# A change to a kernel

A Trainium2 kernel in raw Bass. Each change is traced through the code before it is run; then its result is given, and at the end why.

## The inputs

From the reference program:

~~~python
kernel_name = 'mk_sandwich_d1_jaxref_r8_7fdab2'
_drawn_inputs = setup_inputs
def setup_inputs(seed: int=0):
    np.random.seed(seed)
    _w = jnp.asarray
    def _L0_attn_setup():
        import jax, jax.numpy as jnp
        import numpy as np
        B, T, C, R = (8, 128, 128, 64)
        EPS = 1e-05
        key = jax.random.key(seed)
        ks = jax.random.split(key, 8)
        x = jax.random.normal(ks[0], (B, T, C), dtype=jnp.float32)
        W_attn = jax.random.normal(ks[1], (3 * C, C), dtype=jnp.float32) * 0.02
        W_proj = jax.random.normal(ks[2], (C, C), dtype=jnp.float32) * 0.02
        lora_attn_A = jax.random.normal(ks[3], (C, R), dtype=jnp.float32) * 0.02
        lora_attn_B = jax.random.normal(ks[4], (R, 3 * C), dtype=jnp.float32) * 0.02
        lora_proj_A = jax.random.normal(ks[5], (C, R), dtype=jnp.float32) * 0.02
        lora_proj_B = jax.random.normal(ks[6], (R, C), dtype=jnp.float32) * 0.02
        bn_gamma = jnp.ones((3 * C,), dtype=jnp.float32)
        bn_beta = jnp.zeros((3 * C,), dtype=jnp.float32)
        return {'x': x, 'W_attn': W_attn, 'W_proj': W_proj, 'lora_attn_A': lora_attn_A, 'lora_attn_B': lora_attn_B, 'lora_proj_A': lora_proj_A, 'lora_proj_B': lora_proj_B, 'bn_gamma': bn_gamma, 'bn_beta': bn_beta}
    _L0_attn_in = _L0_attn_setup()
    def _L0_ffn_setup():
        import jax, jax.numpy as jnp
        import numpy as np
        E = 16
        F_C = 2.0
        D = 128
        I = 4 * D
        IS = 2 * D
        B, S = (4, 128)
        key = jax.random.key(seed)
        ks = jax.random.split(key, 8)
        w = 0.02
        return {'hidden_states': jax.random.normal(ks[0], (B, S, D), dtype=jnp.float32), 'gate_w': jax.random.normal(ks[1], (E, D), dtype=jnp.float32) * w, 'Wg': jax.random.normal(ks[2], (E, I, D), dtype=jnp.float32) * w, 'Wu': jax.random.normal(ks[3], (E, I, D), dtype=jnp.float32) * w, 'Wd': jax.random.normal(ks[4], (E, D, I), dtype=jnp.float32) * w, 'Sg': jax.random.normal(ks[5], (IS, D), dtype=jnp.float32) * w, 'Su': jax.random.normal(ks[6], (IS, D), dtype=jnp.float32) * w, 'Sd': jax.random.normal(ks[7], (D, IS), dtype=jnp.float32) * w}
    _L0_ffn_in = _L0_ffn_setup()
    _d = {'L0_attn_x': _L0_attn_in['x'], 'L0_attn_W_attn': _L0_attn_in['W_attn'], 'L0_attn_W_proj': _L0_attn_in['W_proj'], 'L0_attn_lora_attn_A': _L0_attn_in['lora_attn_A'], 'L0_attn_lora_attn_B': _L0_attn_in['lora_attn_B'], 'L0_attn_lora_proj_A': _L0_attn_in['lora_proj_A'], 'L0_attn_lora_proj_B': _L0_attn_in['lora_proj_B'], 'L0_attn_bn_gamma': _L0_attn_in['bn_gamma'], 'L0_attn_bn_beta': _L0_attn_in['bn_beta'], 'L0_ffn_gate_w': _L0_ffn_in['gate_w'], 'L0_ffn_Wg': _L0_ffn_in['Wg'], 'L0_ffn_Wu': _L0_ffn_in['Wu'], 'L0_ffn_Wd': _L0_ffn_in['Wd'], 'L0_ffn_Sg': _L0_ffn_in['Sg'], 'L0_ffn_Su': _L0_ffn_in['Su'], 'L0_ffn_Sd': _L0_ffn_in['Sd']}
    _x0 = _d['L0_attn_x']
    _d['L0_attn_x'] = jax.random.normal(jax.random.fold_in(jax.random.key(seed), 1), (16, 256, 128), dtype=_x0.dtype)
    del _x0
    return _d
def setup_inputs(seed=0):
    import zlib
    import numpy as np
    out = dict(_drawn_inputs(seed))
    spreads = {'L0_attn_bn_gamma': (1.0, 0.2), 'L0_attn_bn_beta': (0.0, 0.1)}
    factors = {}
    for name, (base, spread) in spreads.items():
        noise = np.random.default_rng([zlib.crc32(name.encode()), seed]).standard_normal(out[name].shape)
        drawn = base * np.exp(spread * noise) if base else spread * noise
        out[name] = jnp.asarray(drawn.astype(out[name].dtype))
    for name, factor in factors.items():
        out[name] = (out[name] * factor).astype(out[name].dtype)
    return out
~~~

## The kernel

This version passes the check below. Parts that the changes do not touch are left out, as marked.

~~~python
from contextlib import ExitStack
import concourse.bass as bass
from concourse import mybir
F32 = mybir.dt.float32
BF16 = mybir.dt.bfloat16
F16 = mybir.dt.float16
I32 = mybir.dt.int32
ALU = mybir.AluOpType
ACT = mybir.ActivationFunctionType
AX = mybir.AxisListType.X
P = 128
EPS = 1e-5
MASKED = -1.0e30
ds = bass.ds
def pipeline(eng, body, steps, lo, hi, turn=2):
    for n in range(lo):
        body(n // turn, n % turn)
    with eng.Fori(lo // turn, hi // turn) as h:
        for k in range(turn):
            body(h, k)
    for n in range(hi, steps):
        body(n // turn, n % turn)
def stage(h, k, behind, count, turn=2):
    n = turn * h + k - behind
    if isinstance(n, int) and not 0 <= n < count:
        return None
    return n, h + (k - behind) // turn, (k - behind) % turn
def need(eng, semaphore, value):
    if not isinstance(value, int) or value > 0:
        eng.wait_ge(semaphore, value)
def build(nc, x, low_rank_in, attn_w_in, ffn_w_in, w_experts, out):
    TOK = x.shape[0]
    D = x.shape[1]
    NT = TOK // P
    B = TOK // 256
    R = low_rank_in.shape[0]
    E = w_experts.shape[0]
    CAP = TOK * 2 // E
    NS = CAP // P
    IC = w_experts.shape[2] // (3 * P)
    GU = 2 * IC * P
    SC = (ffn_w_in.shape[1] - E) // (3 * P)
    NG = TOK // 512
    NCH = TOK // P
    ROW = D + E
    DIGITS = 15
    FOUR_BIT = 21
    LEFT = (2 * DIGITS - 2 - FOUR_BIT) // 2 + 1
    UPPER = DIGITS - 8
    SIGNED = 3
    UP64 = 2.0 ** 64
    SCALE = float(D) ** -0.5
    W_UP = 64.0
    XB, OB, AHEAD, LOOKED = 5, 4, 5, 5
    assert D == P and CAP == 512 and E * 8 == P and NCH * E == 512 and NG * 2 == DIGITS + 1
    table = nc.dram_tensor("token_table", [TOK, ROW], F32, kind="Internal").ap()
    SHARES = ((0, 1), (2, 3), (4, 5), (6,), (7,), (8, 9), (10, 11), (12,), (14,), (13, 15))
    LAG = 5
    NPL = len(SHARES)
    planes = [nc.dram_tensor(f"ffn_plane{m}", [TOK, D], F32, kind="Internal").ap() for m in range(NPL)]
    def plane_of(n):
        return [m for m in range(NPL) if n in SHARES[m]][0]
    def opens(n):
        return n == SHARES[plane_of(n)][0]
    def written_before(n):
        share = SHARES[plane_of(n)]
        return share[share.index(n) - 1]
    def closing(m):
        return SHARES[m][-1]
    with ExitStack() as ctx:
        def sb(name, shape, dt=F32):
            return ctx.enter_context(nc.sbuf_tensor(name, shape, dt))
        def sem(name):
            return ctx.enter_context(nc.semaphore(name))
        bank = [ctx.enter_context(nc.psum_tensor(f"bank{i}", [P, 512], F32)) for i in range(8)]
        x_sb = sb("x_sb", [P, NT, D])
        xT = sb("xT", [P, TOK])
        ident = sb("ident", [P, P])
# ... lines 79 to 81 left out
        before = sb("before", [P, P], F16)
# ... lines 83 to 194 left out
        hsum = xn[:, :, :, :].rearrange("p g i d -> p (g i d)")[:, 0:TOK].rearrange("p (t d) -> p t d", d=D)
        arrived = [xT[:, :].rearrange("p (t d) -> p t d", d=D),
                   early[:, :, :].rearrange("p c n -> p (c n)").rearrange("p (t d) -> p t d", d=D)]
# ... lines 198 to 202 left out
        weight = sb("weight", [P, E, NS])
# ... lines 204 to 207 left out
        eo = sb("eo", [P, OB, NS, D])
# ... lines 209 to 278 left out
        plane_loaded = [[sem(f"plane_loaded{i}_{seg}") for seg in range(4)] for i in range(2)]
        plane_added = sem("plane_added")
# ... lines 281 to 298 left out
        kept = sem("kept")
# ... lines 300 to 303 left out
        eo_done = sem("eo_done")
        tail_done = sem("tail_done")
        tail_scaled = sem("tail_scaled")
        eo_scaled = sem("eo_scaled")
        scattered = [sem(f"scattered{i}") for i in range(OB)]
# ... lines 309 to 313 left out
        fin_normed = sem("fin_normed")
        fin_ready_pool = sem("fin_ready_pool")
        fin_ready_dve = sem("fin_ready_dve")
        stored = sem("stored")
        PER_MAX, PER_IDX = 2, 3
        PLACES = 4
        EARLY_ZEROS = 2
        FIRST, PER = 12, 3
        SOFT = ((0, 3 * NT // 4), (3 * NT // 4, NT))
        SOFT_STEP = B + 1
        ON_VECTOR = B - 3
        A_STEPS, A_LO, A_HI = B + 7, 8, B - 2
        def expert(n):
            return n if 0 <= n < E else None
        x_v = x.rearrange("(t q) d -> q t d", q=P)
        out_v = out.rearrange("(t q) d -> q t d", q=P)
        planes_v = [a.rearrange("(q t) d -> q t d", q=P) for a in planes]
        table_v = table.rearrange("(t q) r -> q t r", q=P)
        zeros = hid[:, 0, 0:2, :].rearrange("p c n -> p (c n)")
        TAIL = NPL - 3
        xg_flat = xg[:, :, :, :].rearrange("p k t r -> p (k t r)")
        late_place = [a.rearrange("p (t d) -> p t d", d=D)
                      for a in (w_gu[:, 0, :], w_gu[:, 1, :], xg_flat[:, 0:8 * D], xg_flat[:, 8 * D:16 * D])]
        last_place = hid[:, :, :, :].rearrange("p k c n -> p (k c n)").rearrange("p (t d) -> p t d", d=D)
        LAST = ((0, 4), (4, 12), (12, 20), (20, 28), (28, 32))
        LAST_LOADS = ((0, 4), (4, 12), (12, 20), (20, 32))
        ON_POOL = (0, 2, 3, 6, 7, 10)
        KEPT = 3
# ... lines 342 to 346 left out
        OUT_BANK = (5, 7, 5, 7, 1, 2, 3, 4)
        def quarters_of(step):
            mine = [((step - 3) // 4, (step - 3) % 4)] if 3 <= step < 3 + 4 * KEPT else []
            return mine + ([(KEPT, step - 13)] if step in (13, 14) else [])
        def normed(g, i, width):
            return xn[:, ds(g, 1), i, 0:width].rearrange("p a d -> p (a d)")
        block = ctx.enter_context(nc.Block())
        @block.sync
        def _(sp):
# ... lines 356 to 363 left out
            def zero(m, lo, hi):
                rows = planes[m].rearrange("(q r) d -> q (r d)", q=P).rearrange("q (b n) -> q b n", n=1024)
                sp.dma_start(rows[:, lo:hi, :], zeros.unsqueeze(1).to_broadcast([P, hi - lo, 1024])).then_inc(zeroed, 16)
            sp.wait_ge(zeros_set, 1)
            for m in range(EARLY_ZEROS):
                for b in range(2):
                    zero(m, 2 * b, 2 * b + 2)
            def load_now(n, k):
                need(sp, vals_done, n - 1)
                sp.dma_start(xT_now[:, k, :], xT[:, ds(256 * n, 256)]).then_inc(xT_now_loaded[k], 16)
            def body(h, k):
                if s := stage(h, k, -1, B):
                    load_now(s[0], s[2])
                if s := stage(h, k, 4, B):
                    n, _, kk = s
                    sp.wait_ge(xr_ready, n + 1)
                    sp.dma_start(table_v[:, ds(2 * n, 2), 0:D], xr[:, kk, :, :]).then_inc(xr_stored[kk], 16)
                if s := stage(h, k, 5, B):
                    n, _, kk = s
                    sp.wait_ge(xrT_ready, n + 1)
                    sp.dma_start(xT[:, ds(256 * n, 256)], xrT[:, kk, :]).then_inc(xrT_kept[kk], 16)
# ... lines 385 to 395 left out
                    zero(m, 2 * b, 2 * b + 2)
            def load_plane(m):
                n, k = closing(m), m % 2
                sp.wait_ge(scattered[n % OB], 16 * NS * (n // OB + 1))
                for seg in range(4):
                    t = slice(8 * seg, 8 * seg + 8)
                    if m == TAIL + 1:
                        sp.dma_start(late_place[seg], planes_v[m][:, t, :]).then_inc(late_loaded[seg], 16)
                        continue
                    if m >= 2:
                        sp.wait_ge(plane_added, 4 * (m - 2) + seg + 1)
                    sp.dma_start(arrived[k][:, t, :], planes_v[m][:, t, :]).then_inc(plane_loaded[k][seg], 16)
            for e in range(2, E + 1):
                if e < E:
                    sp.wait_ge(gu_hi_ready, e - 1)
                    sp.wait_ge(gu_lo_ready, e - 1)
                    sp.dma_start(w_gu[:, e % 2, :], w_experts[e, :, 0:GU]).then_inc(gu_loaded[e % 2], 16)
                if e > 2:
                    sp.wait_ge(eo_done, e - 2)
                    sp.dma_start(w_down[:, (e - 1) % 2, :], w_experts[e - 1, :, GU:]).then_inc(down_loaded[(e - 1) % 2], 16)
                for m in range(TAIL + 1):
                    if e == closing(m) + LAG + 2:
                        load_plane(m)
            for m in range(TAIL + 1):
                if closing(m) + LAG + 2 > E:
                    load_plane(m)
            sp.wait_ge(gu_hi_ready, E)
            sp.wait_ge(gu_lo_ready, E)
            sp.wait_ge(xg_turned, E)
            sp.wait_ge(kept, E)
            load_plane(TAIL + 1)
            sp.wait_ge(scattered[(E - 1) % OB], 16 * NS * (E // OB))
            for i, (lo, hi) in enumerate(LAST_LOADS):
                sp.dma_start(last_place[:, lo:hi, :], planes_v[NPL - 1][:, lo:hi, :]).then_inc(sum_loaded[i], 16)
            for g in range(NG):
                on_pool = sum(p < 2 * g + 2 for p in ON_POOL)
                sp.wait_ge(fin_ready_pool, on_pool)
                need(sp, fin_ready_dve, 2 * g + 2 - on_pool)
# ... lines 434 to 436 left out
        def _(pool):
            done = [0]
            def step(ins):
                done[0] += 1
                ins.then_inc(consts_step, 1)
                pool.wait_ge(consts_step, done[0])
            def diagonal(tile, value, base, fill_where=ALU.not_equal):
                return nc.gpsimd.affine_select(out=tile, in_=tile, compare_op=fill_where, fill=value, base=base,
                                               pattern=[[-1, tile.shape[-1]]], channel_multiplier=1)
# ... lines 446 to 455 left out
            def first(h, k):
                if s := stage(h, k, 0, NG):
                    g = s[0]
                    pool.wait_ge(ln1_var, g + 1)
                    need(pool, ln1_done_act, 2 * (g - 1))
                    nc.gpsimd.tensor_tensor(rstd[:, k, :], veps[:, k, :], neg_half[:, 0:4],
                                            ALU.pow).then_inc(ln1_rstd, 1)
# ... lines 463 to 535 left out
            def gather(n):
                k = n % XB
                pool.wait_ge(idx_step, PER_IDX * (n + 1))
                if n >= XB:
                    pool.wait_ge(xg_turned, n - XB + 1)
                    pool.wait_ge(kept, n - XB + 1)
                pool.sem_inc(pool_waited, 1)
                for t in range(NS):
                    nc.gpsimd.indirect_dma_start(
                        out=xg[:, k, t, :], out_offset=None, in_=table[:, :],
                        in_offset=bass.IndirectOffsetOnAxis(ap=idx[:, n, t:t + 1], axis=0)).then_inc(gathered[k], 16)
            def scatter(n):
                k = n % OB
                if n == 0:
                    pool.wait_ge(zeroed, 32 * NPL)
                if n % PLACES == 0:
                    pool.wait_ge(places_ready, n // PLACES + 1)
                if not opens(n):
                    w = written_before(n)
                    pool.wait_ge(scattered[w % OB], 16 * NS * (w // OB + 1))
                if n < E - 1:
                    pool.wait_ge(eo_scaled, n + 1)
                pool.sem_inc(pool_waited, 1)
                for t in range(NS):
                    if n == E - 1:
                        pool.wait_ge(tail_scaled, t + 1)
                    nc.gpsimd.indirect_dma_start(
                        out=planes[plane_of(n)][:, :],
                        out_offset=bass.IndirectOffsetOnAxis(ap=place[:, n, t:t + 1], axis=0),
                        in_=eo[:, k, t, :], in_offset=None,
                        compute_op=ALU.bypass if opens(n) else ALU.add).then_inc(scattered[k], 16)
            for b in range(2):
                pool.wait_ge(xr_stored[b], 16 * (B // 2))
            pool.wait_ge(score_stored, 16)
            for n in range(AHEAD):
                gather(n)
            for n in range(E):
                if n + AHEAD < E:
                    gather(n + AHEAD)
                scatter(n)
            def last_shift(n):
                lo, hi = LAST[n]
                pool.wait_ge(fin_var, n + 1)
                nc.gpsimd.tensor_tensor(fin_rstd[:, lo:hi], fin_veps[:, lo:hi], neg_half[:, 0:hi - lo],
                                        ALU.pow).then_inc(fin_pow, 1)
                nc.gpsimd.tensor_scalar(fin_minus[:, lo:hi], fin_mv[:, lo:hi, 0], -1.0, None, ALU.mult).then_inc(fin_pow, 1)
                pool.wait_ge(fin_pow, 2 * n + 2)
                nc.gpsimd.tensor_tensor(fin_less[:, lo:hi], fin_minus[:, lo:hi], fin_rstd[:, lo:hi],
                                        ALU.mult).then_inc(fin_shift, 1)
            def last_adds(n):
                lo, hi = LAST[n]
                for p in range(lo // 2, hi // 2):
                    if p in ON_POOL:
                        pool.wait_ge(fin_normed, 2 * p + 2)
                        t = slice(2 * p, 2 * p + 2)
                        nc.gpsimd.tensor_tensor(x_sb[:, t, :], x_sb[:, t, :], hsum[:, t, :],
                                                ALU.add).then_inc(fin_ready_pool, 1)
# ... lines 593 to 597 left out
        def _(pe):
            pe.wait_ge(consts_ready, 1)
            def prepare(part):
                if part == 0:
                    pe.wait_ge(attn_loaded, 16 * 2)
                    nc.tensor.matmul(bank[3][:, 0:384], ident[:, :], wa[:, :], start=True, stop=False)
                    nc.tensor.matmul(bank[3][:, 0:384], aat[:, :], ab[:, :], start=False, stop=True).then_inc(prep_pe, 1)
                    nc.tensor.matmul(bank[4][:, 0:D], ident[:, :], wp[:, :], start=True, stop=False)
                    nc.tensor.matmul(bank[4][:, 0:D], pat[:, :], pb[:, :], start=False, stop=True).then_inc(prep_pe, 1)
                elif part == 1:
                    pe.wait_ge(prep_act, 2)
# ... lines 609 to 611 left out
                    last.then_inc(prep_pe, 1)
                    nc.tensor.transpose(bank[6][:, 0:P], wmp[:, :], ident[:, :]).then_inc(prep_pe, 1)
                else:
                    pe.wait_ge(prep_act, 4)
# ... lines 616 to 724 left out
            def turn_queries(n):
                need(pe, z_copied, n)
                need(pe, xrT_ready, n - 6)
                nc.tensor.matmul(bank[0][:, 0:256], mix[:, :], xT[:, ds(256 * n, 256)],
                                 start=True, stop=True).then_inc(z_done, 1)
# ... lines 730 to 744 left out
            def out_quarter(g, j):
                pe.wait_ge(sh_hid, SC * (g + 1))
                if j == 0 and 2 <= g <= KEPT:
                    pe.wait_ge(sh_out_copied, g - 1)
                for c in range(SC):
                    last = nc.tensor.matmul(bank[OUT_BANK[g]][:, j * D:(j + 1) * D],
                                            shid_of[g][:, c, j * P:(j + 1) * P], sd[:, c, :],
                                            start=c == 0, stop=c == SC - 1)
                if j == 3:
                    last.then_inc(sh_out_done, 1)
            def out_quarters(g, lo, hi):
                for j in range(lo, hi):
                    out_quarter(g, j)
            def sum_counts(i):
                pe.wait_ge(counted, i + 1)
                if i >= SIGNED:
                    pe.wait_ge(counted_act, i - SIGNED + 1)
                nc.tensor.matmul(bank[6][:, 0:7], same_expert[:, :], count[:, :],
                                 start=True, stop=True).then_inc(counts_summed, 1)
# ... lines 764 to 803 left out
            def look_up(n):
                pe.wait_ge(started_ready, n + 1)
                if n >= 1:
                    pe.wait_ge(idx_step, PER_IDX * n)
                for t in range(NS):
                    last = nc.tensor.matmul(bank[0][:, t * 33:t * 33 + 33], started[:, n % 2, t * P:(t + 1) * P],
                                            rank_steps[:, n, :], start=True, stop=True)
                last.then_inc(looked_up, 1)
            def turn_tokens(n):
                k = n % XB
                pe.wait_ge(gathered[k], 16 * NS * (n // XB + 1))
                if n >= 1:
                    pe.wait_ge(xgT_lo_ready, n)
                for t in range(NS):
                    last = nc.tensor.transpose(bank[1][:, t * P:(t + 1) * P], xg[:, k, t, 0:D], ident[:, :])
                last.then_inc(xg_turned, 1)
            def product(dst, k, c):
                cols = slice(c * P, (c + 1) * P)
                nc.tensor.matmul(dst, w_gu_hi[:, k, cols], xgT_hi[:, k, :], start=True, stop=False)
                nc.tensor.matmul(dst, w_gu_hi[:, k, cols], xgT_lo[:, k, :], start=False, stop=False)
                return nc.tensor.matmul(dst, w_gu_lo[:, k, cols], xgT_hi[:, k, :], start=False, stop=True)
            def gate_up(n, c):
                if c == 0:
                    pe.wait_ge(gu_lo_ready, n + 1)
                    pe.wait_ge(gu_hi_ready, n + 1)
                    pe.wait_ge(xgT_hi_ready, n + 1)
                    pe.wait_ge(xgT_lo_ready, n + 1)
                need(pe, gelu_done, IC * n + c - 1)
                product(bank[2 + c % 2][:, :], n % 2, c).then_inc(gate_done, 1)
                need(pe, hid_done, IC * n + c - 1)
                product(bank[4 + c % 2][:, :], n % 2, IC + c).then_inc(up_done, 1)
            def down(n):
# ... lines 836 to 840 left out
                for t in range(NS):
# ... lines 842 to 845 left out
                    if tail:
                        last.then_inc(tail_done, 1)
                if not tail:
                    last.then_inc(eo_done, 1)
            look_up(0)
            out_quarters(4, 3, 4)
# ... lines 852 to 866 left out
            for n in range(E + 1):
# ... lines 868 to 877 left out
                if n + LOOKED < E:
                    look_up(n + LOOKED)
                if n < E:
                    gate_up(n, 3)
            pe.wait_ge(eo_scaled, E - 1)
            pe.wait_ge(tail_scaled, NS)
            def sum_tail(b):
                if b % 2 == 0:
                    pe.wait_ge(plane_loaded[TAIL % 2][b // 2], 16 * (TAIL // 2 + 1))
                nc.tensor.matmul(bank[b][:, :], ident[:, :], arrived[TAIL % 2][:, 4 * b:4 * b + 4, :],
                                 start=True, stop=False)
            def sum_running(b):
                if b % 2 == 0:
                    pe.wait_ge(plane_added, 4 * (TAIL - 1) + b // 2 + 1)
                nc.tensor.matmul(bank[b][:, :], ident[:, :], hsum[:, 4 * b:4 * b + 4, :], start=False, stop=False)
            def sum_late(b):
                if b % 2 == 0:
                    pe.wait_ge(late_loaded[b // 2], 16)
                nc.tensor.matmul(bank[b][:, :], ident[:, :], late_place[b // 2][:, b % 2 * 4:b % 2 * 4 + 4, :],
                                 start=False, stop=False)
            def sum_last(b):
                for i, (lo, hi) in enumerate(LAST_LOADS):
                    if lo == 4 * b:
                        pe.wait_ge(sum_loaded[i], 16)
                nc.tensor.matmul(bank[b][:, :], ident[:, :], last_place[:, 4 * b:4 * b + 4, :],
                                 start=False, stop=True).then_inc(summed, 1)
            for b in range(8):
                sum_tail(b)
            for b in range(8):
                sum_running(b)
            for b in range(4):
                sum_late(b)
            sum_last(0)
            for b in range(4, 8):
# ... lines 912 to 916 left out
        def _(act):
# ... lines 918 to 920 left out
            def prepare(part):
                if part == 0:
                    act.wait_ge(prep_pe, 2)
                    nc.scalar.activation(wm_raw[:, :], bank[3][:, 0:384], ACT.Copy).then_inc(prep_act, 1)
                    nc.scalar.activation(wmp[:, :], bank[4][:, 0:D], ACT.Copy).then_inc(prep_act, 1)
                elif part == 1:
                    act.wait_ge(prep_pe, 4)
                    nc.scalar.activation(wmT[:, :].rearrange("p (r k) -> p k r", k=3),
                                         bank[5][:, 0:384].rearrange("p (k r) -> p k r", k=3),
                                         ACT.Copy).then_inc(prep_act, 1)
                    nc.scalar.activation(wmpT[:, :], bank[6][:, 0:P], ACT.Copy).then_inc(prep_act, 1)
                else:
                    act.wait_ge(prep_pe, 6)
                    nc.scalar.activation(wn[:, :, :], bank[3][:, 0:384].rearrange("p (k r) -> p k r", k=3),
                                         ACT.Copy).then_inc(prep_act, 1)
                    nc.scalar.activation(p2T_raw[:, :], bank[4][:, 0:D], ACT.Copy).then_inc(prep_act, 1)
            def first_norm(h, k):
                if s := stage(h, k, 0, NG):
# ... lines 939 to 988 left out
            def soft_exponents(p):
                act.wait_ge(soft_dve[p], 2)
                lo, hi = SOFT[p]
                nc.scalar.activation(logit[:, lo:hi, :], logit[:, lo:hi, :], ACT.Exp).then_inc(soft_exp[p], 1)
            def copy_queries(n, k):
                act.wait_ge(z_done, n + 1)
                need(act, scores_done, n - 1)
                nc.scalar.activation(zT[:, k, :], bank[0][:, 0:256], ACT.Identity,
                                     bias=mix_bias[:, 0:1]).then_inc(z_copied, 1)
# ... lines 998 to 1005 left out
            def count_signs(i):
                k = i % 2
                act.wait_ge(search_step, FIRST + PER * i)
                nc.scalar.activation(below[:, :], cand[:, k, 3:4].bitcast(F32), ACT.Copy, scale=UP64).then_inc(below_ready, 1)
                act.wait_ge(below_ready, i - SIGNED + 1)
                nc.scalar.activation(signs[:, :], by_expert[:, :], ACT.Sign, bias=below[:, 0:1],
                                     scale=UP64 * (1.0 - 2.0 ** -24), accum_out=count[:, 2:3]).then_inc(counted_act, 1)
            def shared(g):
                for c in range(SC):
                    if SIGNED <= SC * g + c < DIGITS:
                        count_signs(SC * g + c)
                    act.wait_ge(sh_gate_done, SC * g + c + 1)
                    need(act, sh_hid, SC * (g - 1) + c + 1)
                    nc.scalar.activation(sgelu[:, c, :], bank[1 + c][:, :], ACT.Gelu).then_inc(sh_gelu, 1)
                    act.wait_ge(sh_up_done, SC * g + c + 1)
                    nc.scalar.activation(sup[:, c, :], bank[3 + c][:, :], ACT.Copy).then_inc(sh_up, 1)
                    for of, j in quarters_of(SC * g + c - 1):
                        if j == 3:
                            keep_out(of)
            def keep_out(g):
                act.wait_ge(sh_out_done, g + 1)
                nc.scalar.activation(hsum[:, 4 * g:4 * g + 4, :],
                                     bank[OUT_BANK[g]][:, :].rearrange("p (j d) -> p j d", d=D),
                                     ACT.Copy).then_inc(sh_out_copied, 1)
            for g in range(NG):
                shared(g)
            keep_out(KEPT)
            def weights_hi(n):
                k = n % 2
                act.wait_ge(gu_loaded[k], 16 * (n // 2 + 1))
                need(act, up_done, IC * (n - 1))
                nc.scalar.activation(w_gu_hi[:, k, :], w_gu[:, k, :], ACT.Copy, scale=W_UP).then_inc(gu_hi_ready, 1)
            def tokens_hi(n):
                act.wait_ge(xg_turned, n + 1)
                need(act, up_done, IC * (n - 1))
                nc.scalar.activation(xgT_hi[:, n % 2, :], bank[1][:, :], ACT.Copy).then_inc(xgT_hi_ready, 1)
            def gelus(n, c):
                act.wait_ge(gate_done, IC * n + c + 1)
                need(act, hid_done, IC * n + c - 1)
                nc.scalar.activation(gelu[:, c % 2, :], bank[2 + c % 2][:, :], ACT.Gelu,
                                     scale=1.0 / W_UP).then_inc(gelu_done, 1)
            weights_hi(0)
            act.wait_ge(consts_ready, 3)
            act.wait_ge(rank_pe, 3)
            nc.scalar.activation(rank_steps[:, :, 0:32], bank[0][:, :].rearrange("p (e j) -> p e j", j=32),
                                 ACT.Copy).then_inc(rank_act, 1)
            for g in range(KEPT + 1, NG):
                keep_out(g)
            tokens_hi(0)
            for n in range(E):
                gelus(n, 0)
                if n + 1 < E:
                    weights_hi(n + 1)
                gelus(n, 1)
                if n + 1 < E:
                    tokens_hi(n + 1)
                gelus(n, 2)
                gelus(n, 3)
            for n, (lo, hi) in enumerate(LAST):
                act.wait_ge(fin_shift, n + 1)
                for i in range(lo, hi):
                    nc.scalar.activation(hsum[:, i, :], bank[i // 4][:, i % 4 * D:i % 4 * D + D], ACT.Identity,
                                         bias=fin_less[:, i:i + 1], scale=fin_rstd[:, i:i + 1]).then_inc(fin_normed, 1)
        @block.vector
        def _(dve):
# ... lines 1071 to 1074 left out
            def stats(h, j, k):
# ... lines 1076 to 1087 left out
                dve.wait_ge(ln1_step, 2 + LN1 * (g + 1))
                nc.vector.tensor_scalar(veps[:, k, :], mv[:, k, :, 1], EPS, None, ALU.add).then_inc(ln1_var, 1)
                if before_this:
                    shift_and_norm(g - 1, 1 - k, 1)
            def shift_and_norm(g, k, i):
                if i == 0:
                    dve.wait_ge(ln1_rstd, g + 1)
                    need(dve, ln1_done_act, 2 * (g - 1))
                    nc.vector.scalar_tensor_tensor(out=shiftm[:, k, :], in0=mv[:, k, :, 0], scalar=-1.0,
                                                   in1=rstd[:, k, :], op0=ALU.mult, op1=ALU.mult).then_inc(ln1_shift, 1)
                nc.vector.tensor_scalar(normed(g, i, D), x_sb[:, ds(4 * g + i, 1), :].rearrange("p a d -> p (a d)"),
                                        mv[:, k, i, 0:1], rstd[:, k, i:i + 1], ALU.subtract,
                                        ALU.mult).then_inc(ln1_done, 1)
# ... lines 1101 to 1204 left out
            def soft_less_max(p):
                lo, hi = SOFT[p]
                dve.wait_ge(logits_done, hi // 2)
                lg = bank[(7, 1)[p]][:, 0:(hi - lo) * E].rearrange("p (t e) -> p t e", e=E)
                nc.vector.tensor_reduce(rmax[:, lo:hi], lg, AX, ALU.max).then_inc(soft_dve[p], 1)
                dve.wait_ge(soft_dve[p], 1)
                nc.vector.tensor_tensor(logit[:, lo:hi, :], lg, rmax[:, lo:hi].unsqueeze(2).to_broadcast([P, hi - lo, E]),
                                        ALU.subtract).then_inc(soft_dve[p], 1)
            def soft_sum(p):
                lo, hi = SOFT[p]
                dve.wait_ge(soft_exp[p], 1)
                nc.vector.tensor_reduce(rsum[:, lo:hi], logit[:, lo:hi, :], AX, ALU.add).then_inc(soft_dve[p], 1)
            def soft_scale(p):
                lo, hi = SOFT[p]
                dve.wait_ge(soft_dve[p], 3)
                nc.vector.reciprocal(rinv[:, lo:hi], rsum[:, lo:hi]).then_inc(soft_dve[p], 1)
                dve.wait_ge(soft_dve[p], 4)
                nc.vector.tensor_tensor(score[:, lo:hi, :], logit[:, lo:hi, :],
                                        rinv[:, lo:hi].unsqueeze(2).to_broadcast([P, hi - lo, E]),
                                        ALU.mult).then_inc(soft_dve[p], 1)
# ... lines 1225 to 1297 left out
                def flat(a):
                    return a[:, :, :].rearrange("p e j -> p (e j)")
# ... lines 1300 to 1320 left out
            def start_slots(n):
                if n >= 2:
                    dve.wait_ge(looked_up, n - 1)
                nc.vector.tensor_scalar(started[:, n % 2, :], slot_row[:, :], first_rank[:, n:n + 1], None,
                                        ALU.is_ge).then_inc(started_ready, 1)
            def index(n):
                dve.wait_ge(looked_up, n + 1)
                lk = bank[0][:, 0:NS * 33].rearrange("p (t j) -> p t j", j=33)
                nc.vector.tensor_tensor(passed[:, :, :], lk[:, :, 0:32], slot_col[:, :, :], ALU.is_le).then_inc(idx_step, 1)
                dve.wait_ge(idx_step, PER_IDX * n + 1)
                nc.vector.tensor_reduce(passed_sum[:, :], passed[:, :, :], AX, ALU.add).then_inc(idx_step, 1)
                dve.wait_ge(idx_step, PER_IDX * n + 2)
                nc.vector.scalar_tensor_tensor(out=idx[:, n, :], in0=lk[:, :, 32], scalar=32.0, in1=passed_sum[:, :],
                                               op0=ALU.mult, op1=ALU.add).then_inc(idx_step, 1)
            def places(b):
                of = slice(PLACES * b, PLACES * (b + 1))
                dve.wait_ge(idx_step, PER_IDX * PLACES * (b + 1))
                nc.vector.tensor_scalar(low_part[:, of, :], idx[:, of, :], P - 1, 5, ALU.bitwise_and,
                                        ALU.logical_shift_left).then_inc(place_step, 1)
                dve.wait_ge(place_step, b + 1)
                nc.vector.scalar_tensor_tensor(out=place[:, of, :], in0=idx[:, of, :], scalar=7, in1=low_part[:, of, :],
                                               op0=ALU.logical_shift_right, op1=ALU.bitwise_or).then_inc(places_ready, 1)
            def add_plane(m, seg):
                dve.wait_ge(plane_loaded[m % 2][seg], 16 * (m // 2 + 1))
                if m >= 1:
                    dve.wait_ge(plane_added, 4 * (m - 1) + seg + 1)
                for t in (slice(8 * seg, 8 * seg + 4), slice(8 * seg + 4, 8 * seg + 8)):
                    last = nc.vector.tensor_tensor(hsum[:, t, :], hsum[:, t, :], arrived[m % 2][:, t, :], ALU.add)
                last.then_inc(plane_added, 1)
            def keep_scores(n):
                dve.wait_ge(gathered[n % XB], 16 * NS * (n // XB + 1))
                nc.vector.tensor_scalar(weight[:, n, :].unsqueeze(2), xg[:, n % XB, :, D + n:D + n + 1], 1.0 / W_UP, None,
                                        ALU.mult).then_inc(kept, 1)
            def weights_lo(n):
                k = n % 2
                dve.wait_ge(gu_hi_ready, n + 1)
                need(dve, up_done, IC * (n - 1))
                for cols in (slice(0, GU // 2), slice(GU // 2, GU)):
                    last = nc.vector.scalar_tensor_tensor(out=w_gu_lo[:, k, cols], in0=w_gu[:, k, cols], scalar=W_UP,
                                                          in1=w_gu_hi[:, k, cols], op0=ALU.mult, op1=ALU.subtract)
                last.then_inc(gu_lo_ready, 1)
            def tokens_lo(n):
                k = n % 2
                dve.wait_ge(xgT_hi_ready, n + 1)
                need(dve, up_done, IC * (n - 1))
                nc.vector.tensor_tensor(xgT_lo[:, k, :], bank[1][:, :], xgT_hi[:, k, :],
                                        ALU.subtract).then_inc(xgT_lo_ready, 1)
            def scale_out(n):
                k = n % OB
                if n >= OB:
                    dve.wait_ge(scattered[k], 16 * NS * (n // OB))
                dve.wait_ge(kept, n + 1)
                if n == E - 1:
                    for t in range(NS):
                        dve.wait_ge(tail_done, t + 1)
                        nc.vector.tensor_scalar(eo[:, k, t, :], bank[2 + t][:, 0:D],
                                                weight[:, n, t:t + 1], None, ALU.mult).then_inc(tail_scaled, 1)
                    return
                dve.wait_ge(eo_done, n + 1)
                nc.vector.tensor_tensor(eo[:, k, :, :], bank[6 + n % 2][:, :].rearrange("p (t d) -> p t d", d=D),
                                        weight[:, n, :].unsqueeze(2).to_broadcast([P, NS, D]),
                                        ALU.mult).then_inc(eo_scaled, 1)
            def hidden(n, c):
                if c == 0:
                    need(dve, eo_done, n - 1)
                dve.wait_ge(gelu_done, IC * n + c + 1)
                dve.wait_ge(up_done, IC * n + c + 1)
                nc.vector.tensor_tensor(hid[:, n % 2, c, :], gelu[:, c % 2, :], bank[4 + c % 2][:, :],
                                        ALU.mult).then_inc(hid_done, 1)
            for n in range(2):
                start_slots(n)
            for n in range(LOOKED):
                index(n)
                if n + 2 < LOOKED:
                    start_slots(n + 2)
            places(0)
            weights_lo(0)
            tokens_lo(0)
            keep_scores(0)
            ADDS = {}
            for m in range(TAIL):
                for seg in range(4):
                    at = E if m == TAIL - 1 else closing(m) + LAG + (seg + 2) // 4
                    ADDS.setdefault(at, []).append((m, seg))
            dve.wait_ge(zeroed, 32 * NPL)
            dve.wait_ge(sh_out_copied, NG)
            for n in range(E + 1):
                later = n + LOOKED
                adds = ADDS.get(n, ())
                if n < E:
                    hidden(n, 0)
                if later < E:
                    start_slots(later)
                if n + 1 < E:
                    weights_lo(n + 1)
                if n >= 1:
                    scale_out(n - 1)
                if n < E:
                    hidden(n, 1)
                if n + 1 < E:
                    tokens_lo(n + 1)
                    keep_scores(n + 1)
                if n < E:
                    hidden(n, 2)
                if n == E - 1:
                    hidden(n, 3)
                for m, seg in adds:
                    if seg >= 2 and n < E:
                        add_plane(m, seg)
                if n < E - 1:
                    hidden(n, 3)
                if later < E:
                    index(later)
                    if later % PLACES == PLACES - 1:
                        places(later // PLACES)
                for m, seg in adds:
                    if seg < 2 or n == E:
                        add_plane(m, seg)
            def last_stats(n):
                lo, hi = LAST[n]
                for i in range(lo, hi):
                    if i % 4 == 0:
                        dve.wait_ge(summed, i // 4 + 1)
                    nc.vector.bn_stats(fin_stat[:, i, :], bank[i // 4][:, i % 4 * D:i % 4 * D + D]).then_inc(fin_step, 1)
            def last_var(n):
                lo, hi = LAST[n]
                dve.wait_ge(fin_step, lo + hi)
                for i in range(lo, hi):
                    nc.vector.bn_aggr(fin_mv[:, i, :], fin_stat[:, i, :]).then_inc(fin_step, 1)
                dve.wait_ge(fin_step, 2 * hi)
                nc.vector.tensor_scalar(fin_veps[:, lo:hi], fin_mv[:, lo:hi, 1], EPS, None, ALU.add).then_inc(fin_var, 1)
            def last_add(n):
                lo, hi = LAST[n]
                for p in range(lo // 2, hi // 2):
                    if p not in ON_POOL:
                        dve.wait_ge(fin_normed, 2 * p + 2)
                        t = slice(2 * p, 2 * p + 2)
                        nc.vector.tensor_tensor(x_sb[:, t, :], x_sb[:, t, :], hsum[:, t, :],
                                                ALU.add).then_inc(fin_ready_dve, 1)
# ... lines 1460 to 1466 left out
def kernel(**inputs):
# ... lines 1468 to 1473 left out
    n_exp, hidden, d = wg.shape
# ... lines 1475 to 1487 left out
    args = {k: nc.dram_tensor(f"in_{k}", v.shape, mybir.dt.from_np(v.dtype), kind="ExternalInput").ap()
            for k, v in arrays.items()}
    out = nc.dram_tensor("out", (x.shape[0] * x.shape[1], d), F32, kind="ExternalOutput").ap()
# ... lines 1491 to 1494 left out
~~~

## The check

Each version is built for the chip and then run in the instruction-level simulator with its race detector on. The run must end, and the outputs must be finite and agree with the reference within bounds. A version can fail by a data race, a semaphore race, a deadlock, NaN or inf, wrong values, a read of memory that it has not written, or a refusal by the build. The simulator fills memory that was never written with NaN and refuses most reads of bytes that still belong to an earlier tile.

## Change 1, to the kernel above

~~~diff
--- before.py
+++ after.py
@@ -51,11 +51,12 @@
     UP64 = 2.0 ** 64
     SCALE = float(D) ** -0.5
     W_UP = 64.0
-    XB, OB, AHEAD, LOOKED = 5, 4, 5, 5
+    XB, OB, AHEAD, LOOKED = 5, 5, 5, 5
     assert D == P and CAP == 512 and E * 8 == P and NCH * E == 512 and NG * 2 == DIGITS + 1
     table = nc.dram_tensor("token_table", [TOK, ROW], F32, kind="Internal").ap()
-    SHARES = ((0, 1), (2, 3), (4, 5), (6,), (7,), (8, 9), (10, 11), (12,), (14,), (13, 15))
-    LAG = 5
+    SHARES = ((0,), (1,), (2,), (3,), (4,), (5, 6), (7, 8), (9,), (10, 12), (11, 13), (14, 15))
+    LOAD_AT = (5, 6, 7, 8, 10, 12, 15, 16)
+    ORDER = tuple(range(13)) + (14, 13, 15)
     NPL = len(SHARES)
     planes = [nc.dram_tensor(f"ffn_plane{m}", [TOK, D], F32, kind="Internal").ap() for m in range(NPL)]
     def plane_of(n):
@@ -317,7 +318,7 @@
         stored = sem("stored")
         PER_MAX, PER_IDX = 2, 3
         PLACES = 4
-        EARLY_ZEROS = 2
+        EARLY_ZEROS = 3
         FIRST, PER = 12, 3
         SOFT = ((0, 3 * NT // 4), (3 * NT // 4, NT))
         SOFT_STEP = B + 1
@@ -330,7 +331,7 @@
         planes_v = [a.rearrange("(q t) d -> q t d", q=P) for a in planes]
         table_v = table.rearrange("(t q) r -> q t r", q=P)
         zeros = hid[:, 0, 0:2, :].rearrange("p c n -> p (c n)")
-        TAIL = NPL - 3
+        LATE = NPL - 2
         xg_flat = xg[:, :, :, :].rearrange("p k t r -> p (k t r)")
         late_place = [a.rearrange("p (t d) -> p t d", d=D)
                       for a in (w_gu[:, 0, :], w_gu[:, 1, :], xg_flat[:, 0:8 * D], xg_flat[:, 8 * D:16 * D])]
@@ -399,7 +400,7 @@
                 sp.wait_ge(scattered[n % OB], 16 * NS * (n // OB + 1))
                 for seg in range(4):
                     t = slice(8 * seg, 8 * seg + 8)
-                    if m == TAIL + 1:
+                    if m == LATE:
                         sp.dma_start(late_place[seg], planes_v[m][:, t, :]).then_inc(late_loaded[seg], 16)
                         continue
                     if m >= 2:
@@ -413,17 +414,15 @@
                 if e > 2:
                     sp.wait_ge(eo_done, e - 2)
                     sp.dma_start(w_down[:, (e - 1) % 2, :], w_experts[e - 1, :, GU:]).then_inc(down_loaded[(e - 1) % 2], 16)
-                for m in range(TAIL + 1):
-                    if e == closing(m) + LAG + 2:
+                for m, at in enumerate(LOAD_AT):
+                    if e == at:
                         load_plane(m)
-            for m in range(TAIL + 1):
-                if closing(m) + LAG + 2 > E:
-                    load_plane(m)
+            load_plane(LATE - 1)
             sp.wait_ge(gu_hi_ready, E)
             sp.wait_ge(gu_lo_ready, E)
             sp.wait_ge(xg_turned, E)
             sp.wait_ge(kept, E)
-            load_plane(TAIL + 1)
+            load_plane(LATE)
             sp.wait_ge(scattered[(E - 1) % OB], 16 * NS * (E // OB))
             for i, (lo, hi) in enumerate(LAST_LOADS):
                 sp.dma_start(last_place[:, lo:hi, :], planes_v[NPL - 1][:, lo:hi, :]).then_inc(sum_loaded[i], 16)
@@ -572,7 +571,7 @@
             for n in range(E):
                 if n + AHEAD < E:
                     gather(n + AHEAD)
-                scatter(n)
+                scatter(ORDER[n])
             def last_shift(n):
                 lo, hi = LAST[n]
                 pool.wait_ge(fin_var, n + 1)
@@ -881,28 +880,21 @@
                     gate_up(n, 3)
             pe.wait_ge(eo_scaled, E - 1)
             pe.wait_ge(tail_scaled, NS)
-            def sum_tail(b):
-                if b % 2 == 0:
-                    pe.wait_ge(plane_loaded[TAIL % 2][b // 2], 16 * (TAIL // 2 + 1))
-                nc.tensor.matmul(bank[b][:, :], ident[:, :], arrived[TAIL % 2][:, 4 * b:4 * b + 4, :],
-                                 start=True, stop=False)
-            def sum_running(b):
-                if b % 2 == 0:
-                    pe.wait_ge(plane_added, 4 * (TAIL - 1) + b // 2 + 1)
-                nc.tensor.matmul(bank[b][:, :], ident[:, :], hsum[:, 4 * b:4 * b + 4, :], start=False, stop=False)
             def sum_late(b):
                 if b % 2 == 0:
                     pe.wait_ge(late_loaded[b // 2], 16)
                 nc.tensor.matmul(bank[b][:, :], ident[:, :], late_place[b // 2][:, b % 2 * 4:b % 2 * 4 + 4, :],
                                  start=False, stop=False)
+            def sum_running(b):
+                if b % 2 == 0:
+                    pe.wait_ge(plane_added, 4 * (LATE - 1) + b // 2 + 1)
+                nc.tensor.matmul(bank[b][:, :], ident[:, :], hsum[:, 4 * b:4 * b + 4, :], start=True, stop=False)
             def sum_last(b):
                 for i, (lo, hi) in enumerate(LAST_LOADS):
                     if lo == 4 * b:
                         pe.wait_ge(sum_loaded[i], 16)
                 nc.tensor.matmul(bank[b][:, :], ident[:, :], last_place[:, 4 * b:4 * b + 4, :],
                                  start=False, stop=True).then_inc(summed, 1)
-            for b in range(8):
-                sum_tail(b)
             for b in range(8):
                 sum_running(b)
             for b in range(4):
@@ -1044,6 +1036,16 @@
                 need(act, hid_done, IC * n + c - 1)
                 nc.scalar.activation(gelu[:, c % 2, :], bank[2 + c % 2][:, :], ACT.Gelu,
                                      scale=1.0 / W_UP).then_inc(gelu_done, 1)
+            def scale_out(n):
+                k = n % OB
+                if n >= OB:
+                    act.wait_ge(scattered[k], 16 * NS * (n // OB))
+                act.wait_ge(kept, n + 1)
+                act.wait_ge(eo_done, n + 1)
+                for t in range(NS):
+                    last = nc.scalar.activation(eo[:, k, t, :], bank[6 + n % 2][:, t * D:(t + 1) * D], ACT.Copy,
+                                                scale=weight[:, n, t:t + 1])
+                last.then_inc(eo_scaled, 1)
             weights_hi(0)
             act.wait_ge(consts_ready, 3)
             act.wait_ge(rank_pe, 3)
@@ -1056,6 +1058,8 @@
                 gelus(n, 0)
                 if n + 1 < E:
                     weights_hi(n + 1)
+                if n >= 1:
+                    scale_out(n - 1)
                 gelus(n, 1)
                 if n + 1 < E:
                     tokens_hi(n + 1)
@@ -1365,21 +1369,14 @@
                 need(dve, up_done, IC * (n - 1))
                 nc.vector.tensor_tensor(xgT_lo[:, k, :], bank[1][:, :], xgT_hi[:, k, :],
                                         ALU.subtract).then_inc(xgT_lo_ready, 1)
-            def scale_out(n):
+            def scale_tail(n):
                 k = n % OB
-                if n >= OB:
-                    dve.wait_ge(scattered[k], 16 * NS * (n // OB))
+                dve.wait_ge(scattered[k], 16 * NS * (n // OB))
                 dve.wait_ge(kept, n + 1)
-                if n == E - 1:
-                    for t in range(NS):
-                        dve.wait_ge(tail_done, t + 1)
-                        nc.vector.tensor_scalar(eo[:, k, t, :], bank[2 + t][:, 0:D],
-                                                weight[:, n, t:t + 1], None, ALU.mult).then_inc(tail_scaled, 1)
-                    return
-                dve.wait_ge(eo_done, n + 1)
-                nc.vector.tensor_tensor(eo[:, k, :, :], bank[6 + n % 2][:, :].rearrange("p (t d) -> p t d", d=D),
-                                        weight[:, n, :].unsqueeze(2).to_broadcast([P, NS, D]),
-                                        ALU.mult).then_inc(eo_scaled, 1)
+                for t in range(NS):
+                    dve.wait_ge(tail_done, t + 1)
+                    nc.vector.tensor_scalar(eo[:, k, t, :], bank[2 + t][:, 0:D],
+                                            weight[:, n, t:t + 1], None, ALU.mult).then_inc(tail_scaled, 1)
             def hidden(n, c):
                 if c == 0:
                     need(dve, eo_done, n - 1)
@@ -1397,24 +1394,23 @@
             weights_lo(0)
             tokens_lo(0)
             keep_scores(0)
-            ADDS = {}
-            for m in range(TAIL):
-                for seg in range(4):
-                    at = E if m == TAIL - 1 else closing(m) + LAG + (seg + 2) // 4
-                    ADDS.setdefault(at, []).append((m, seg))
+            def adds_of(n):
+                lo = 5 * (n - 4) // 2 + n % 2 if n >= 4 else 0
+                return range(lo, 4 * LATE) if n == E else range(lo, lo + 3 - n % 2) if n >= 4 else range(0)
             dve.wait_ge(zeroed, 32 * NPL)
             dve.wait_ge(sh_out_copied, NG)
             for n in range(E + 1):
                 later = n + LOOKED
-                adds = ADDS.get(n, ())
                 if n < E:
                     hidden(n, 0)
                 if later < E:
                     start_slots(later)
                 if n + 1 < E:
                     weights_lo(n + 1)
-                if n >= 1:
-                    scale_out(n - 1)
+                if n == E:
+                    scale_tail(E - 1)
+                for q in adds_of(n)[0:2]:
+                    add_plane(q // 4, q % 4)
                 if n < E:
                     hidden(n, 1)
                 if n + 1 < E:
@@ -1422,20 +1418,13 @@
                     keep_scores(n + 1)
                 if n < E:
                     hidden(n, 2)
-                if n == E - 1:
-                    hidden(n, 3)
-                for m, seg in adds:
-                    if seg >= 2 and n < E:
-                        add_plane(m, seg)
-                if n < E - 1:
                     hidden(n, 3)
                 if later < E:
                     index(later)
                     if later % PLACES == PLACES - 1:
                         places(later // PLACES)
-                for m, seg in adds:
-                    if seg < 2 or n == E:
-                        add_plane(m, seg)
+                for q in adds_of(n)[2:]:
+                    add_plane(q // 4, q % 4)
             def last_stats(n):
                 lo, hi = LAST[n]
                 for i in range(lo, hi):
~~~

### Trace

1. The hunks in order.
 - Constants: OB 4→5. `SHARES` has 11 planes, with `LOAD_AT`, `ORDER` and NPL=11. `LAG` goes.
 - `EARLY_ZEROS` 2→3: zeroing of `planes`, `zeroed`.
 - `TAIL` (was NPL-3) gives way to `LATE = NPL - 2` = 9.
 - sync: `load_plane` compares with `LATE`; the load points come from `LOAD_AT`; then `load_plane(LATE - 1)`, `load_plane(LATE)`. The wait on `scattered[(E - 1) % OB]` is kept as text.
 - gpsimd: `scatter(ORDER[n])`, 14 before 13.
 - tensor: `sum_tail` removed; `sum_running` opens banks 0-7.
 - scalar: new `scale_out`, reading banks 6/7 and `weight`, writing `eo`, incrementing `eo_scaled`.
 - vector: only `scale_tail` remains of the scaling; `adds_of` replaces `ADDS`.

2. Sizes: TOK=4096, E=16, NS=4, IC=4, NT=32. Planes: 0-4 hold experts 0-4, 5 (5,6), 6 (7,8), 7 (9), 8 (10,12), 9 (11,13), 10 (14,15). All 16 experts appear once. `eo` grows by one slot, 4·128·4 = 2048 bytes per partition; the full SBUF total cannot be formed from the printed lines.

3. Do the scatter semaphores still count right under `ORDER`? With OB=5, each `scattered[k]` gains 64 per scatter. k=0 serves 0, 5, 10, 15 (final 256). k=1 serves 1, 6, 11; k=2 serves 2, 7, 12; k=3 serves 3, 8, 13; k=4 serves 4, 9, 14 (final 192 each). Swapping 14 and 13 touches different slots, so no slot's order changes. Second writers: 6 waits slot 0 ≥ 128, 8 waits slot 2 ≥ 128, 12 waits slot 0 ≥ 192, 13 waits slot 1 ≥ 192 (11), 15 waits slot 4 ≥ 192 (14). Each names the right predecessor.

4. Can `add_plane` wait for a plane that is never loaded? `adds_of`: n=4 gives 0-2, n=5 3-4, n=6 5-7, n=7 8-9, n=10 15-17, n=12 20-22, n=13 23-24, n=14 25-27, n=15 28-29, n=16 30-35. All 36 quarters come once, in order. The tightest is q=24 (plane 6, segment 0) at n=13, before `hidden(13, 1)`. Its load is at e=15, behind `eo_done >= 13`, that is `down(12)`. Previously `scale_out(12)` waited for `eo_done >= 13` at that same point of the Vector stream, so the unchanged PE order lets it through without `hidden(13, 1)`. `scattered[3] >= 128` is expert 8, and `plane_added >= 17..20` was reached by q=19 at n=11. Likewise q=28 at n=15 needs e=16, `eo_done >= 14`, reached earlier. Nothing here stalls.

5. Does `scale_out` on the Scalar engine form a cycle? At n it stands between `gelus(n, 0)` and `gelus(n, 1)`, waiting `eo_done >= n`. `gate_up(n, 1)` needs only `gelu_done >= 4n`, and `gate_up(n, 2)` needs `gelu_done >= 4n+1`, met by `gelus(n, 0)`. The old Vector wait between `hidden(n, 0)` and `hidden(n, 1)` gave PE the same reach. The exact place of `down` in the loop is left out. Slot reuse: `scale_out(5)` waits slot 0 ≥ 64, `scale_out(14)` waits slot 4 ≥ 128; both right. `weight` is guarded by `kept >= n+1`.

6. Is the new activation legal? ScalarE may read PSUM; the [P,1] scale is a per-partition pointer operand, and the output is SBUF. Only the last of four increments `eo_scaled`; the Trainium skill's PSUM page calls that queue strict FIFO. Whether the builder takes a pointer scale with `ACT.Copy` is not decided by a printed line, though the Trainium skill's ScalarE tables page lists pointer scales without excluding that function.

7. The closing sums. `sum_tail` carried waits on `plane_loaded` and the `start=True`. Planes 0-8 are now added on Vector, and `sum_running` waits `plane_added >= 33..36` in steps, then opens each bank with `start=True`. The banks' earlier readers are covered by `eo_scaled >= 15` and `tail_scaled >= 4`. `sum_late` adds plane 9 and `sum_last` plane 10, so every plane is counted once. Part of the last loop is left out.

8. Loads on sync. `load_plane(8)`: closing 12, slot 2 ≥ 192, right. `load_plane(9)`: closing 13, slot 3 ≥ 64·3 = 192, right; the `late_place` bytes are guarded by `gu_hi_ready`, `gu_lo_ready`, `xg_turned`, `kept` at E.

9. Does the unchanged line before the last plane's loads still wait for expert 15? It reads `sp.wait_ge(scattered[(E - 1) % OB], 16 * NS * (E // OB))`. Before: slot 15%4=3, value 64·4=256, and slot 3 served 3, 7, 11, 15, so 256 meant all landed. Now: slot 15%5=0, value 64·(16//5)=64·3=192. Slot 0 reaches 192 once 0, 5 and 10 have landed. Expert 15 is the fourth user, and its completion would be 256. The wait therefore passes without scatter 15.

10. Does some other wait on sync cover it? The strongest neighbour is slot 3 ≥ 192, scatter 13. In `ORDER` scatter 15 is issued after 13, and it additionally waits for `tail_scaled` 1..4. Sync waits for neither `tail_scaled`, `tail_done` nor slot 4. So `sp.dma_start(last_place..., planes_v[NPL - 1]...)` reads `ffn_plane10` with nothing ordering it against scatter 15's accumulating writes there. The DMA page of the Trainium skill says only the completion semaphore orders one DMA after another.

11. A second consequence: `last_place` is all of `hid`. The old wait on scatter 15 implied `down(15)` had finished reading `hid`, through `tail_done` and `tail_scaled`. With 192 and scatter 13 only `eo_scaled >= 15`, that is `down(14)`, is implied; `xg_turned` and `kept` at 16 come before `gate_up(15)` ends. The load into `hid` can overlap `hidden(15, c)` writes and `down(15)` reads of `hid[:, 1, ...]`. Two unordered pairs follow from one stale count.

12. Could it be a semaphore race instead? Scatter 12, earlier on the Pool queue, waits slot 0 ≥ 192, so expert 15's increments begin only after 192 is reached; the value 192 has one meaning. The fault is in memory ordering.

13. Weighing: no deadlock or illegal space was established, and the scatter counts are otherwise right. The missing order in steps 9-11 exists on every schedule, in DRAM and in SBUF; wrong sums would only follow from it. The forecast is that the race detector stops on the last plane's loads.

Verdict before the run: it fails with a data race (chance of passing: 3 in 100).

### Result

The version failed with a data race.

~~~text
RaceCondition: Single-core race (core 0)
READ(ffn_plane10) without proper synchronization with prior op WRITE(ffn_plane10) that updates scattered0 to 208, but this READ only waited on scattered0 >= 192. Both are SDMA packets (numbered per (queue, engine) ring, over the whole run, in the order their producers registered them): prior is packet #124 on SWDGE queue 0 (qPoolDynamic) engine 0; current is packets on HWDGE queue of SP (qSPDynamicHW) engines 0,1,2,3,4,5,6,7,8,9,10,11,12,13,14,15 (#152 on engine 0): different DMA queues, and nothing but a waited semaphore orders packets across queues. Remedy: wait the earlier DMA's semaphore b [cut]
Prior Instruction I-1306 :  PL DMACopy out=[dt.float32@ffn_plane10_set:[[128, 4096], [1, 128]]] in=[dt.float32@eo_set:[[2560, 128], [1, 128]], dt.int32@place_set+60:[[64, 128], [1, 1]], R[Pool_last_index_1304]] queue=qPoolDynamic mode=Copy oob_is_err=True cce_op=AluOpType.add single_packet=False ant_dge_precooked=False  update:S[scattered0]+=16
Current Instruction I-377 :  SP DMACopy wait:S[scattered0]>=192 out=[dt.float32@hid_set:[[4096, 128], [1, 512]]] in=[dt.float32@ffn_plane10_set:[[4096, 128], [1, 512]]] queue=qSPDynamicHW mode=Copy oob_is_err=True cce_op=AluOpType.bypass single_packet=False ant_dge_precooked=True  update:S[sum_loaded0]+=16
~~~

## Trying a fix

Step 9 found this. In the message, I-377 is the sync load of `ffn_plane10` with `scattered0` >= 192, and I-1306 is an expert 15 scatter packet reaching 208. The repair must make that wait count 256, which also closes step 11's `hid` overlap.

~~~diff
--- before.py
+++ after.py
@@ -424,5 +424,5 @@
             sp.wait_ge(kept, E)
             load_plane(LATE)
-            sp.wait_ge(scattered[(E - 1) % OB], 16 * NS * (E // OB))
+            sp.wait_ge(scattered[(E - 1) % OB], 16 * NS * ((E - 1) // OB + 1))
             for i, (lo, hi) in enumerate(LAST_LOADS):
                 sp.dma_start(last_place[:, lo:hi, :], planes_v[NPL - 1][:, lo:hi, :]).then_inc(sum_loaded[i], 16)
~~~

The count becomes 64·(15//5 + 1) = 256, all four users of slot 0. Scatter 15 itself waits for scatter 14 and for `tail_scaled`, so plane 10 and `hid` are both settled. Nothing before scatter 15 needs the final loads, so no cycle appears. The other printed `scattered` counts use n // OB with the right offset. The remaining risk is a later fault hidden behind this one, or one in left-out lines. Chance of passing: 90 in 100.

The patched version passed the check.

The run confirms that a count of 256 lets this version pass; it was not run on a chip. The patch cures the fault: the last loads now follow scatter 15, as they did before the change, and no part of the change is given up. The `hid` overlap was never reported by a message, so it rests on the code alone. No other printed `scattered` wait needs mending.

## Why change 1 failed

The unchanged count `16 * NS * (E // OB)` fits the last expert only when `OB` divides `E`. With four slots it did, and that protected both the plane's rows and `hid`. The rule comes from the Trainium skill's DMA page: only a waited completion semaphore makes sure that a DMA reads what an earlier DMA wrote. A chip would be harmed too: the load can read rows that still lack expert 15's additions.

The trace in hindsight. Step 9 decided it, and step 10 named the pair that was reported.

Two side claims are false. Step 10, "nor slot 4": sync does wait on slot 4, for 64 in `load_plane(4)` and 128 in `load_plane(7)`, but not for the 192 of expert 14. Step 5, "needs only `gelu_done >= 4n`": `gate_up(n, 1)` also needs `hid_done >= 4n`.

Step 11's overlap on `hid` follows from the printed waits; the patched version's wait covers it through `tail_scaled` and `tail_done`. Steps 5 and 7 leaned on partly left-out lines. Step 6's doubt about `ACT.Copy` with a pointer scale is settled for the build and simulator, since the patched version keeps it and passes.

To carry over. When a change alters the number of ring slots, recompute every unchanged wait whose count uses that number: for the last item it is (last index // slots + 1) uses, which equals items // slots only if the slots divide the items.
